# A change to a kernel

A Trainium2 kernel in raw Bass. Each change is traced through the code before it is run; then its result is given, and at the end why.

## The inputs

The reference program's inputs, by name, type and shape:

~~~text
x: float32 [2500, 256]
src: int32 [40000]
dst: int32 [40000]
edge_attr_256: float32 [40000, 256]
L0_gnn_W_l_f: float32 [128, 256]
L0_gnn_b_l_f: float32 [128]
L0_gnn_W_r_f: float32 [128, 256]
L0_gnn_W_l_b: float32 [128, 256]
L0_gnn_b_l_b: float32 [128]
L0_gnn_W_r_b: float32 [128, 256]
L0_gnn_gamma: float32 [256]
L0_gnn_beta: float32 [256]
L0_mix_wq: float32 [256, 256]
L0_mix_wk: float32 [256, 256]
L0_mix_wv: float32 [256, 256]
L0_mix_wo: float32 [256, 256]
L0_mix_bo: float32 [256]
L0_mix_ln_k_g: float32 [64]
L0_mix_ln_k_b: float32 [64]
L0_mix_ln_v_g: float32 [64]
L0_mix_ln_v_b: float32 [64]
L0_ffn_router_w: float32 [8, 256]
L0_ffn_w1: float32 [8, 256, 256]
L0_ffn_b1: float32 [8, 256]
L0_ffn_w2: float32 [8, 256, 256]
L0_ffn_b2: float32 [8, 256]
L1_gnn_W1: float32 [256, 256]
L1_gnn_b1: float32 [256]
L1_gnn_W2: float32 [256, 256]
L1_gnn_b2: float32 [256]
L1_mix_Wqkv: float32 [256, 768]
L1_mix_Wout: float32 [256, 256]
L1_mix_gamma: float32 [256]
L1_ffn_W1: float32 [256, 1024]
L1_ffn_b1: float32 [1024]
L1_ffn_Wg: float32 [1024, 8]
L1_ffn_bg: float32 [8]
L1_ffn_Wd: float32 [8, 1024, 256]
L1_ffn_bd: float32 [8, 256]
~~~

## The kernel

This version passes the check below. Parts that the changes do not touch are left out, as marked.

~~~python
import math
from contextlib import ExitStack, nullcontext
import concourse.bass as bass
from concourse import mybir
F32 = mybir.dt.float32
F16 = mybir.dt.float16
BF16 = mybir.dt.bfloat16
I32 = mybir.dt.int32
I16 = mybir.dt.int16
ALU = mybir.AluOpType
ACT = mybir.ActivationFunctionType
AX = mybir.AxisListType
NODES, DIM, EDGES = 2500, 256, 40000
P = 125
TILES = NODES // P
KB = DIM // 128
CHUNK = 4 * P
CHUNKS = NODES // CHUNK
EDGE_TILES = EDGES // P
BLOCKS, SET_BLOCKS, LANE_BLOCKS = -(-EDGES // 128), 8, 2
LANE, LANES_AT_ONCE = 32, 4
SETS = -(-BLOCKS // SET_BLOCKS)
LANES = SETS * LANES_AT_ONCE
# ... lines 24 to 29 stand in the diff
HEAD0, HEAD1 = DIM // HEADS0, DIM // HEADS1
LN_EPS = 1e-5
STRIP = 25
STRIPS = NODES // STRIP
# ... lines 34 to 39 left out
RECORDS, RECORD = EDGES // ALIGNED + 1, 128 + 128 + ALIGNED
HALF = DIM // 2
# ... lines 42 to 44 left out
def load_rows(engine, out, in_, sem):
    cut = P // 16 * 16
    engine.dma_start(out[:cut], in_[:cut]).then_inc(sem, 16)
    engine.dma_start(out[cut:P], in_[cut:P]).then_inc(sem, 16)
class Chain:
    def __init__(self, sem):
        self.sem, self.n = sem, 0
# ... lines 52 to 60 left out
    def sb(self, name, shape, dtype=F32, scope=None):
        return (scope or self.ctx).enter_context(self.nc.sbuf_tensor(name, shape, dtype))
    def ps(self, name, shape, dtype=F32, scope=None):
        return (scope or self.ctx).enter_context(self.nc.psum_tensor(name, shape, dtype))
    def sem(self, name, recycled=True):
        sem = self.free.pop() if self.free else self.ctx.enter_context(self.nc.semaphore(name))
        if recycled:
            self.used.append(sem)
        return sem
    def retire(self):
        done, self.used = self.used, []
# ... lines 72 to 75 left out
    for sem in semaphores:
# ... lines 77 to 98 left out
def layer_norm(p, c, name, x, xn, xn_T, measured_before=False):
# ... lines 100 to 105 left out
        turned = p.ps(f"{name}_turned", [128, 4, 512], scope=scope)
# ... lines 107 to 156 left out
        self.A, self.ident, self.wide = A, c.ident, wide
        G = self.GROUPS
        sb = lambda name, shape, dtype=F32: p.sb("ek_" + name, shape, dtype, scope)
        sem = lambda name, recycled=True: p.sem("ek_" + name, recycled)
# ... lines 161 to 167 left out
        late = adj[:, TILES - 5:, :].rearrange("p t n -> p (t n)")
# ... lines 169 to 187 left out
        self.places_turned, self.keys_turned_bank, self.turned = places[:, 0:WINDOWS], keys[:, 0:WINDOWS], keys[0:1, 0:P]
# ... lines 189 to 283 left out
def neighbour_sums(p, c, A, made_first, ek, adj, x, xn, xn_T, parts, sums, row_size, w_kv):
    nc = p.nc
    BATCHES, RING = 4, 4
# ... lines 287 to 291 left out
        sb = lambda n, shape, dtype=F32: p.sb(f"nm_{n}", shape, dtype, scope)
        sem = lambda n: p.sem(f"nm_{n}")
# ... lines 294 to 299 left out
        ident = sb("ident", [P, P], F16)
# ... lines 301 to 304 left out
        banks = p.ps("nm_banks", [128, 8, 512], scope=scope)
        acc, turned, total, projected = banks[:P, 0:2], banks[:P, 2:4].bitcast(F16), banks[:, 4:6], banks[:P, 6:8]
# ... lines 307 to 313 left out
        w_loaded, sized, w_turned, w_kept = sem("w_loaded"), sem("sized"), sem("w_turned"), sem("w_kept")
        projected_ready, high_ready, low_ready = sem("projected_ready"), sem("high_ready"), sem("low_ready")
        made, hot_ready, hot_used = sem("made"), sem("hot_ready"), sem("hot_used")
        pool_hot_ready, keys_ready = sem("pool_hot_ready"), sem("keys_ready")
        window_kept, turn_ready, turn_kept = sem("window_kept"), sem("turn_ready"), sem("turn_kept")
# ... lines 319 to 484 left out
                def project(t):
                    pe.wait_ge(copied, t + 1)
                    if t >= 2:
                        pe.wait_ge(low_ready, t - 1)
                    for k in range(KB):
                        last = nc.tensor.matmul(projected[:, t % 2, 0:DIM], xn_T[:, k, t * P:(t + 1) * P], w[:, k, :],
                                                start=(k == 0), stop=(k == KB - 1))
                    last.then_inc(projected_ready, 1)
# ... lines 493 to 590 left out
def general_sums(p, c, A, flag, parts, sums):
    nc = p.nc
    SUB, GROUP, BATCH = 2, 2, 4
    BLOCKS, GROUPS, BATCHES = EDGE_TILES // SUB, TILES // GROUP, TILES // BATCH
    W = HALF + 1
    with ExitStack() as scope:
        sb = lambda n, shape, dtype=F32: p.sb(f"gs_{n}", shape, dtype, scope)
        sem = lambda n: p.sem(f"gs_{n}")
# ... lines 599 to 607 left out
        rows = p.ps("gs_rows", [P, CHUNKS, 512], scope=scope)
        turned = p.ps("gs_turned", [P, 2, 512], F32, scope)
# ... lines 610 to 748 left out
    BANKS = 4
    SIDE = DIM + 1
    with ExitStack() as scope:
        sb = lambda name, shape, dtype=F32: p.sb("la_" + name, shape, dtype, scope)
# ... lines 753 to 768 left out
        projected = p.ps("la_projected", [P, BANKS, 512], scope=scope)
        vk = p.ps("la_vk", [128, KB, 512], scope=scope)
        product = p.ps("la_product", [128, KB, 512], scope=scope)
        sem = lambda n: p.sem("la_" + n)
        loaded, projected_ready, kept, squared, summed = sem("loaded"), sem("projected_ready"), sem("kept"), sem("squared"), sem("summed")
# ... lines 774 to 803 left out
                def project(t):
                    if t >= BANKS:
                        pe.wait_ge(kept, t - BANKS + 1)
                        pe.wait_ge(squared, t - BANKS + 1)
                    for k in range(KB):
                        last = nc.tensor.matmul(projected[:, t % BANKS, :], xn_T[:, k, t * P:(t + 1) * P], w_kv[:, k, :],
                                                start=(k == 0), stop=(k == KB - 1))
                    last.then_inc(projected_ready, 1)
# ... lines 812 to 930 left out
        self.A = A
        self.rows, self.columns = p.sb("sg_w_r", [128, KB, DIM], scope=scope), p.sb("sg_columns", [HALF, 3, 2], scope=scope)
        self.bo = p.sb("sg_bo", [P, DIM], scope=scope)
        self.w_loaded, self.loaded = p.sem("sg_w_loaded", False), p.sem("sg_loaded", False)
# ... lines 935 to 941 left out
    done = p.retire()
    with ExitStack() as scope:
        sb = lambda name, shape, dtype=F32: p.sb("sg_" + name, shape, dtype, scope)
        w_r, columns, bo, w_loaded, loaded = weights.rows, weights.columns, weights.bo, weights.w_loaded, weights.loaded
# ... lines 946 to 951 left out
        turned = p.ps("sg_turned", [HALF, 2, 512], scope=scope)
        mixed = p.ps("sg_mixed", [P, 2, 512], scope=scope)
        back = p.ps("sg_back", [P, 2, 512], scope=scope)
        sem = lambda n: p.sem("sg_" + n)
# ... lines 956 to 1081 left out
        self.A = A
# ... lines 1083 to 1096 left out
        sb = lambda name, shape, dtype=F32: p.sb("el_" + name, shape, dtype, scope)
        sem = lambda name: p.sem("el_" + name)
# ... lines 1099 to 1104 left out
        self.up_i, self.up, self.down = sb("up_i", [TILES, SETS], I32), sb("up", [TILES, SETS]), sb("down", [TILES, SETS])
        self.start_i, self.start, self.end = sb("start_i", [TILES, 1], I32), sb("start", [TILES, 1]), sb("end", [TILES, 1])
        self.limit_i, self.limit = sb("limit_i", [TILES, 1], I32), sb("limit", [TILES, 1])
        self.offset_i, self.offset = sb("offset_i", [128, 1], I32), sb("offset", [128, 1])
        self.first, self.stop, self.spread = sb("first", [TILES, 1]), sb("stop", [TILES, 1]), sb("spread", [TILES, 1])
        self.loaded, self.reduced, self.stored, self.spread_out = sem("loaded"), sem("reduced"), sem("stored"), sem("spread_out")
# ... lines 1111 to 1195 left out
        sb = lambda n, shape, dtype=F32: p.sb(f"{name}_{n}", shape, dtype, scope)
# ... lines 1197 to 1238 left out
    def __init__(self, p, c, scope, name, top, rows=P, before=None, number=None):
        self.nc, self.c, self.top, self.rows = p.nc, c, top, rows
        self.tiles = (top * NODES + EXPERTS * (rows - 1)) // rows
        sb = lambda n, shape, dtype=F32: p.sb(f"{name}_{n}", shape, dtype, scope)
        W = TILES * EXPERTS
        self.width = W
        self.earlier = sb("earlier", [P, P])
# ... lines 1246 to 1251 left out
        self.first = [sb(f"first{i}", [P, EXPERTS]) for i in range(2)]
# ... lines 1253 to 1257 left out
        self.before = p.ps(f"{name}_before", [P, top, W], scope=scope) if before is None else before
# ... lines 1259 to 1324 left out
class Origins:
    def __init__(self, p, scope, name, top, tiles):
        self.nc, self.top, self.tiles = p.nc, top, tiles
        sb = lambda n, shape, dtype=F32: p.sb(f"{name}_{n}", shape, dtype, scope)
# ... lines 1329 to 1338 left out
        self.late = sb("late", [128, tiles])
# ... lines 1340 to 1390 left out
    def scalar_steps(self, act):
        act.wait_ge(self.tiles_hot, 1)
        self.nc.scalar.activation(self.values[:, 0], self.hot_tile[:], ACT.Copy, scale=self.part[:]).then_inc(self.parted, 1)
    def tensor_steps(self, pe, found):
        nc, n = self.nc, self.top * TILES
        pe.wait_ge(self.parted, 2)
        for j in range(n):
            if j % 5 == 0:
# ... lines 1399 to 1405 stand in the diff
    with ExitStack() as scope:
        sb = lambda name, shape, dtype=F32: p.sb("mx_" + name, shape, dtype, scope)
        sem = lambda n, recycled=True: p.sem("mx_" + n, recycled)
        gate = Gate(p, scope, "mg", TOP)
        banks = p.ps("mx_banks", [128, 8, 512], scope=scope)
        by_choice = lambda n: banks[:P, n, 0:TOP * TILES * EXPERTS].rearrange("p (n w) -> p n w", n=TOP)
        way = Dispatch(p, c, scope, "md", TOP, 128, by_choice(1), by_choice(2))
        TILED = way.tiles
        origin = Origins(p, scope, "mo", TOP, TILED)
        found = banks[:, 3, 0:2 * TILED].rearrange("p (k t) -> p k t", k=2)
        logits = banks[:P, 0, 0:TILES * EXPERTS].rearrange("p (t e) -> p t e", e=EXPERTS)
        turned, up, back, down = banks[:, 0:2], banks[:, 2:4], banks[:, 4:6], banks[:, 6:8]
# ... lines 1418 to 1424 stand in the diff
        rows = sb("rows", [128, RING, DIM])
        rows_T = sb("rows_T", [128, 2, KB * 128])
# ... lines 1427 to 1433 stand in the diff
        turn_ready, turn_kept, up_ready, pre_ready, hidden_ready = (sem("turn_ready"), sem("turn_kept"), sem("up_ready"),
                                                                    sem("pre_ready"), sem("hidden_ready"))
        back_ready, back_kept, down_ready, result_ready = sem("back_ready"), sem("back_kept"), sem("down_ready"), sem("result_ready")
        written = [sem(f"written{u}", False) for u in range(RESULTS)]
        answered = [[sem(f"answered{n}_{q}") for q in range(CHUNKS)] for n in range(TOP)]
# ... lines 1439 to 1445 stand in the diff
            @block.sync
# ... lines 1447 to 1461 stand in the diff
                sp.wait_ge(stored, 32)
                sp.wait_ge(based, TILES)
                for q in range(CHUNKS):
                    for n in range(TOP):
# ... lines 1466 to 1471 stand in the diff
                way.pool_steps(pool)
                origin.pool_steps(pool)
                for t in range(TILES):
                    nc.gpsimd.tensor_tensor(x[:, t, :], x[:, t, :], xn[:, t, 0:DIM], ALU.add).then_inc(based, 1)
                pool.wait_ge(stored, 32)
                pool.wait_ge(origin.ready, 1)
                for i in range(TILED + RING):
                    if i < TILED:
                        if i >= RING:
                            pool.wait_ge(turn_ready, i - RING + 1)
                        nc.gpsimd.indirect_dma_start(
                            out=rows[:, i % RING, :], out_offset=None, in_=xn_rows, in_offset=bass.IndirectOffsetOnAxis(
                                ap=origin.node[:, i:i + 1].bitcast(mybir.dt.uint32), axis=0)).then_inc(got[i % RING], 16)
                    j = i - RING
                    if j >= 0:
                        pool.wait_ge(result_ready, j + 1)
                        nc.gpsimd.indirect_dma_start(out=answers, out_offset=bass.IndirectOffsetOnAxis(
                            ap=origin.number[:, j:j + 1].bitcast(mybir.dt.uint32), axis=0), in_=result[:, j % RESULTS, :],
                            in_offset=None, bounds_check=TOP * NODES - 1, oob_is_err=False).then_inc(written[j % RESULTS], 16)
            @block.tensor
            def _(pe):
                def turn(i):
                    pe.wait_ge(got[i % RING], 16 * (i // RING + 1))
                    if i >= 2:
                        pe.wait_ge(turn_kept, i - 1)
                    for k in range(KB):
                        last = nc.tensor.transpose(turned[:, i % 2, k * 128:(k + 1) * 128], rows[:, i % RING, k * 128:(k + 1) * 128], c.ident[:])
                    last.then_inc(turn_ready, 1)
                def raise_up(i, expert):
                    pe.wait_ge(turn_kept, i + 1)
                    if i >= 2:
                        pe.wait_ge(pre_ready, i - 1)
                    for k in range(KB):
                        last = nc.tensor.matmul(up[:, i % 2, 0:DIM], rows_T[:, i % 2, k * 128:(k + 1) * 128],
                                                w1[:, bass.ds(expert * (KB * DIM) + k * DIM, DIM)], start=(k == 0), stop=(k == KB - 1))
                    last.then_inc(up_ready, 1)
                def turn_back(i):
# ... lines 1509 to 1511 left out
                    for k in range(KB):
                        last = nc.tensor.transpose(back[:, i % 2, k * 128:(k + 1) * 128], hidden[:, i % 2, k * 128:(k + 1) * 128], c.ident[:])
                    last.then_inc(back_ready, 1)
                def bring_down(i, expert):
                    pe.wait_ge(back_kept, i + 1)
                    if i >= 2:
                        pe.wait_ge(result_ready, i - 1)
                    for k in range(KB):
# ... lines 1520 to 1525 stand in the diff
                        for q in range(first, last_chunk):
                            lane = q % 4 * LANE
                            last = nc.tensor.matmul(banks[lane:lane + LANE, 4 + q % 4, 0:CHUNK] if q < 4 else banks[0:LANE, 3, 0:CHUNK],
                                                    router[:, k, :], xn_T[:, k, q * CHUNK:(q + 1) * CHUNK], start=(k == 0), stop=(k == KB - 1))
                            if k == KB - 1:
                                last.then_inc(routed, 1)
                for q in range(CHUNKS):
                    pe.wait_ge(logits_kept, q + 1)
# ... lines 1534 to 1541 stand in the diff
                for i in range(-3, TILED):
                    if i + 3 < TILED:
                        turn(i + 3)
                    if 0 <= i + 2 < TILED:
                        experts[(i + 2) % 3] = owner(pe, i + 2)
                        raise_up(i + 2, experts[(i + 2) % 3])
                    if 0 <= i + 1 < TILED:
# ... lines 1549 to 1554 stand in the diff
                    act.wait_ge(routed, q + 1)
                    lane = q % 4 * LANE
# ... lines 1557 to 1564 stand in the diff
                            act.wait_ge(up_ready, i + 2)
                        act.wait_ge(turn_ready, i + 4)
                        nc.scalar.activation(rows_T[:, (i + 3) % 2, :], turned[:, (i + 3) % 2, 0:KB * 128], ACT.Copy).then_inc(turn_kept, 1)
# ... lines 1568 to 1573 stand in the diff
                def then(instruction):
                    chain.tick(instruction)
# ... lines 1576 to 1587 left out
                dve.wait_ge(w_loaded, WEIGHTS * 16)
                experts = {}
                for i in range(-3, TILED):
                    if 0 <= i + 2 < TILED:
# ... lines 1592 to 1596 left out
                        nc.vector.tensor_tensor(hidden[:, m % 2, :], up[:, m % 2, 0:DIM], b1[:, bass.ds(experts[m % 3] * DIM, DIM)],
                                                ALU.add).then_inc(pre_ready, 1)
                    if 0 <= i + 1 < TILED:
# ... lines 1600 to 1603 left out
                        nc.vector.tensor_copy(hidden_T[:, m % 2, :], back[:, m % 2, 0:KB * 128]).then_inc(back_kept, 1)
                    if i >= 0:
                        dve.wait_ge(down_ready, i + 1)
                        if i >= RESULTS:
                            dve.wait_ge(written[i % RESULTS], 16 * (i // RESULTS))
                        nc.vector.tensor_tensor(result[:, i % RESULTS, :], down[:, i % 2, 0:DIM], b2[:, bass.ds(experts[i % 3] * DIM, DIM)],
                                                ALU.add).then_inc(result_ready, 1)
                dve.wait_ge(based, TILES)
                def measure(t):
                    dve.wait_ge(added, (t + 1) * TOP)
                    nc.vector.bn_stats(c.stats[:, t * 6:(t + 1) * 6], x[:, t, :])
                for t in range(TILES):
                    for n in range(TOP):
# ... lines 1617 to 1619 left out
                        nc.vector.scalar_tensor_tensor(x[:, t, :], answer[n][:, t, :], gate.best[n][:, t:t + 1], x[:, t, :],
                                                       ALU.mult, ALU.add).then_inc(added, 1)
                    if t >= 1:
# ... lines 1623 to 1633 stand in the diff
    with ExitStack() as scope:
        sb = lambda name, shape: p.sb("nf_" + name, shape, scope=scope)
        mean, var, half, std = (sb(n, [P, TILES]) for n in ("mean", "var", "half", "std"))
        rows = sb("rows", [P, TILES, DIM])
        turned = p.ps("nf_turned", [128, BANKS, 512], scope=scope)
        projected = p.ps("nf_projected", [P, BANKS, 512], scope=scope)
        sem = lambda n: p.sem("nf_" + n)
        chain = Chain(sem("chain"))
        var_ready, std_ready, normed, transposed = sem("var_ready"), sem("std_ready"), sem("normed"), sem("transposed")
        copied, ready, kept, stored = sem("copied"), sem("ready"), sem("kept"), sem("stored")
        s = c.stats[:].rearrange("p (t k) -> p k t", k=6)
        with nc.Block() as block:
# ... lines 1646 to 1652 stand in the diff
                              rows[:, q * SIZE:(q + 1) * SIZE, :], stored)
                others.sync(sp)
                clear(sp, done)
                sp.wait_ge(stored, 32 * PARTS)
            @block.vector
            def _(dve):
                def add_bias(t):
                    dve.wait_ge(ready, t + 1)
                    nc.vector.tensor_tensor(rows[:, t, :], projected[:, t % BANKS, 0:DIM], b[:], ALU.add).then_inc(kept, 1)
# ... lines 1662 to 1681 left out
            def _(pe):
                def project(t):
                    pe.wait_ge(copied, t + 1)
                    if t >= BANKS:
                        pe.wait_ge(kept, t - BANKS + 1)
                    for k in range(KB):
                        last = nc.tensor.matmul(projected[:, t % BANKS, 0:DIM], xn_T[:, k, t * P:(t + 1) * P], w[:, k, :],
                                                start=(k == 0), stop=(k == KB - 1))
                    last.then_inc(ready, 1)
# ... lines 1691 to 1711 left out
class Attention:
    KEYS, PEAK, PAIRS_AT, SCALE = TILES // 2, TILES // 2, TILES // 2 + 1, 3 * TILES - 8
# ... lines 1714 to 1718 left out
        self.ident, self.zero = c.ident, c.zero
        self.x, self.xn, self.xn_T, self.in_degree, self.w = x, xn, xn_T, in_degree, w
        sb = lambda name, shape, dtype=F32: p.sb("at_" + name, shape, dtype, scope)
        sem = lambda n: p.sem("at_" + n)
# ... lines 1723 to 1729 left out
        self.bank = p.ps("at_bank", [128, 3, 512], scope=scope)
# ... lines 1731 to 1742 left out
        nc, bank, xn_T, w = self.nc, self.bank, self.xn_T, self.w
# ... lines 1744 to 1767 left out
        n, second = divmod(u - self.PAIRS_AT, 2)
# ... lines 1769 to 1819 left out
        nc, x, xn, bank, w, chain = self.nc, self.x, self.xn, self.bank, self.w, self.chain
# ... lines 1821 to 1837 left out
        t, late = divmod(u - self.PAIRS_AT - 1, 2)
# ... lines 1839 to 1905 left out
    def scalar(self, act, u, h):
        nc, xn, bank = self.nc, self.xn, self.bank
# ... lines 1908 to 1912 left out
        t, late = divmod(u - self.PAIRS_AT - 1, 2)
# ... lines 1914 to 1917 left out
        if 0 <= t < TILES:
# ... lines 1919 to 1927 left out
            if late and h == 0:
                act.wait_ge(self.k_less, t + 1)
                nc.scalar.activation(xn[:, t, 0:DIM], xn[:, t, 0:DIM], ACT.Exp).then_inc(self.k_exped, 1)
# ... lines 1931 to 1937 left out
        if self.OUTS < u <= self.OUTS + TILES // 2 and h == 0:
            for t in (2 * (u - self.OUTS) - 2, 2 * (u - self.OUTS) - 1):
                act.wait_ge(self.out_ready, t + 1)
                act.wait_ge(self.correlated, TILES)
                nc.scalar.activation(xn[:, t, 0:DIM], bank[:P, t % 3, 0:DIM], ACT.Copy).then_inc(self.out_kept, 1)
# ... lines 1943 to 1955 stand in the diff
        gathered = sb("gathered", [128, GATHERED, DIM])
# ... lines 1957 to 1961 left out
        projected = p.ps("em_projected", [128, BANKS, 2, DIM], scope=scope)
        lane_sum = p.ps("em_lane_sum", [128, 512], scope=scope)
        total = p.ps("em_total", [P, 512], scope=scope)
        got = [sem(f"got{u}", False) for u in range(GATHERED)]
        numbered, ordered = sem("numbered"), sem("ordered")
        projected_ready, pre_ready, hidden_ready = sem("projected_ready"), sem("pre_ready"), sem("hidden_ready")
# ... lines 1968 to 1970 left out
        def pair_slots(k):
            at, n = slots(k // SET_PAIRS).start + 2 * (k % SET_PAIRS), len(blocks_of(k))
            return hidden[:, at:at + n, :]
        with nc.Block() as block:
# ... lines 1975 to 1982 stand in the diff
                for n in range(BLOCKS):
                    if n >= GATHERED:
                        pool.wait_ge(pre_ready, (n - GATHERED) // 2 + 1)
                    nc.gpsimd.indirect_dma_start(
                        out=gathered[:, n % GATHERED, :], out_offset=None, in_=table, in_offset=bass.IndirectOffsetOnAxis(
                            ap=lanes.which[:, n:n + 1].bitcast(mybir.dt.uint32), axis=0)).then_inc(got[n % GATHERED], 16)
# ... lines 1989 to 2000 stand in the diff
                def sum_lanes(s):
# ... lines 2002 to 2014 left out
                def sum_tiles(s):
                    for t in tiles_after(s):
                        first = pe.value_load(lanes.firsts[0:1, t, 0:1], min_val=0, max_val=SETS - TILE_SETS)
# ... lines 2018 to 2021 left out
                        for k in range(TILE_SETS):
                            last = nc.tensor.matmul(total[:, 0:DIM], tile_hot[:, t % 2, k, :],
                                                    part[:, bass.ds(first + k, 1), :].rearrange("p a d -> p (a d)"),
                                                    start=(k == 0), stop=(k == TILE_SETS - 1))
# ... lines 2026 to 2032 stand in the diff
                        sum_lanes(s - 1)
# ... lines 2034 to 2041 left out
            def _(dve):
                def tile_hots(s):
                    for t in tiles_after(s):
                        first = dve.value_load(lanes.firsts[0:1, t, 0:1], min_val=0, max_val=SETS - TILE_SETS)
# ... lines 2046 to 2055 left out
                for s in range(SETS):
                    if s >= 2:
                        dve.wait_ge(lane_summed, s - 1)
                    at = slice(s * LANES_AT_ONCE, (s + 1) * LANES_AT_ONCE)
                    nc.vector.tensor_tensor(hot[:, s % 2], order[:, 0:LANE].unsqueeze(1).broadcast_to([128, SET_BLOCKS, LANE]),
                                            lanes.place[:, at, :].rearrange("p l b -> p (l b)").unsqueeze(2)
                                            .broadcast_to([128, SET_BLOCKS, LANE]), ALU.is_equal).then_inc(hot_ready, 1)
# ... lines 2063 to 2073 stand in the diff
                    if s >= 1:
# ... lines 2075 to 2077 left out
            def _(act):
                def keep_lanes(s):
                    act.wait_ge(lane_summed, s + 1)
                    nc.scalar.activation(part[:, s, :], lane_sum[:, 0:DIM], ACT.Copy).then_inc(lane_kept, 1)
                def keep_tiles(s):
                    for t in tiles_after(s):
                        act.wait_ge(tile_summed, t + 1)
                        nc.scalar.activation(hidden_sum[:, t, :], total[:, 0:DIM], ACT.Copy).then_inc(tile_kept, 1)
# ... lines 2086 to 2100 left out
def general_messages(p, c, A, lanes, w1, table, hidden_sum):
    nc = p.nc
    with ExitStack() as scope:
        sb = lambda name, shape, dtype=F32: p.sb("gm_" + name, shape, dtype, scope)
        sem = lambda n: p.sem("gm_" + n)
        order = sb("order", [128, NODES], I16)
        attr = sb("attr", [128, SET_BLOCKS * DIM])
        which = sb("which", [128, 1], I32)
        gathered, hidden = sb("gathered", [128, DIM]), sb("hidden", [128, DIM])
        hot = sb("hot", [128, TILES, P])
        projected = p.ps("gm_projected", [128, 512], scope=scope)
        total = p.ps("gm_total", [P, 4, 512], scope=scope)
        made, loaded, copied, passed, got = sem("made"), sem("loaded"), sem("copied"), sem("passed"), sem("got")
        projected_ready, pre_ready, hidden_ready = sem("projected_ready"), sem("pre_ready"), sem("hidden_ready")
# ... lines 2115 to 2189 left out
    done = p.retire()
# ... lines 2191 to 2193 left out
        turned = p.ps("ms_turned", [128, 2, 512], scope=scope)
# ... lines 2195 to 2240 left out
class EdgeWeights:
    LOADS = 5
    def __init__(self, p, A, scope):
        self.A = A
        self.qkv, self.out = p.sb("at_w", [128, KB, 3 * DIM], scope=scope), p.sb("at_w_out", [128, KB, DIM], scope=scope)
        self.second = p.sb("em_w2", [128, KB, DIM], scope=scope)
        self.b2, self.gamma = p.sb("em_b2", [P, DIM], scope=scope), p.sb("at_gamma", [P, DIM], scope=scope)
        self.loaded = p.sem("at_loaded")
    def sync(self, sp):
        A, by_block = self.A, lambda a: a.rearrange("(k p) n -> p k n", p=128)
        sp.dma_start(self.qkv[:], by_block(A["Wqkv"])).then_inc(self.loaded, 16)
        sp.dma_start(self.out[:], by_block(A["Wout"])).then_inc(self.loaded, 16)
# ... lines 2253 to 2259 stand in the diff
        hidden_sum = p.sb("hidden_sum", [P, TILES, DIM], scope=scope)
        w = EdgeWeights(p, A, scope)
# ... lines 2262 to 2271 stand in the diff
    nc = p.nc
    HB = HIDDEN // 128
    RECORD = HIDDEN + DIM + 1
    STAGES, RING, RESULTS, HALVES = 4, 6, 4, 2 * TILES
    LAST = TILES - 4
    with ExitStack() as scope:
# ... lines 2278 to 2280 left out
        banks = p.ps("oe_banks", [128, 8, 512], scope=scope)
# ... lines 2282 to 2286 left out
        up, down, gated_bank = banks[:, 0:2], banks[:, 0:2], banks[:, 2]
        logits = banks[:P, 3, 0:TILES * EXPERTS].rearrange("p (t e) -> p t e", e=EXPERTS)
        turned = banks[:, 4:8]
        table = nc.dram_tensor("oe_table", [NODES, RECORD], F32).ap()
        w1 = sb("w1", [128, KB, HIDDEN])
        wg = sb("wg", [128, HB, LANE])
        fold = sb("fold", [128, EXPERTS])
        b1 = sb("b1", [128, HB])
# ... lines 2295 to 2297 left out
        logits_T = sb("logits_T", [128, 2, CHUNK])
        result = sb("result", [128, RESULTS, DIM])
        xn_T = xn_T_flat[:].rearrange("p (k n) -> p k n", k=KB)
        rows = hidden[:, 0:RING * RECORD].rearrange("p (u d) -> p u d", d=RECORD)
        rows_T = xn_T_flat[:, 0:4 * HIDDEN].rearrange("p (u n) -> p u n", n=HIDDEN)
# ... lines 2303 to 2526 left out
def gps_layers(nc, A, out, upto=99):
    with ExitStack() as ctx:
# ... lines 2529 to 2532 left out
        xn_T_flat, xn_T = xn_T, xn_T[:].rearrange("p (k n) -> p k n", k=KB)
# ... lines 2534 to 2543 left out
        done = p.sem("done")
# ... lines 2545 to 2549 left out
def graph_layers(p, c, A, state, x, xn, xn_T, graph, upto):
    nc = p.nc
    made_first = Constants(p, c)
    in_degree = p.sb("in_degree", [P, TILES], scope=graph)
    lanes = EdgeLanes(p, A, graph)
    with ExitStack() as layer0:
# ... lines 2556 to 2568 left out
        if upto >= 1:
            linear_attention(p, c, A, x, xn_T, mixer, reloaded, lanes, w_kv, own)
            sage_and_mix(p, c, x, xn_T, sums, row_size, in_degree, mixer, reloaded, lanes, own)
    if upto >= 2:
# ... lines 2573 to 2581 stand in the diff
    keep = lambda a: np.ascontiguousarray(np.asarray(a))
    longer = lambda name, n, fill: np.concatenate([keep(i[name]), np.full(n - EDGES, fill, keep(i[name]).dtype)])
    attr = np.concatenate([keep(i["edge_attr_256"]), np.zeros((BLOCKS * 128 - EDGES, DIM), np.float32)])
# ... lines 2585 to 2627 left out
~~~

## The check

Each version is built for the chip and then run in the instruction-level simulator with its race detector on. The run must end, and the outputs must be finite and agree with the reference within bounds. A version can fail by a data race, a semaphore race, a deadlock, NaN or inf, wrong values, a read of memory that it has not written, or a refusal by the build. The simulator fills memory that was never written with NaN and refuses most reads of bytes that still belong to an earlier tile. The race detector takes semaphore waits and drains, with what follows from them, as order. Queue order serves between TensorE's matmuls and transposes, except in the row-tile case below; on another engine it does not order a compute instruction's write after an earlier compute instruction's read, whatever the distance. It also counts as data races, when nothing orders them, two engines on one PSUM bank and 32-partition quadrant, reads included; two matmuls from different row tiles of one tiling mode into one bank and quadrant; and two Pool instructions in which different Q7 cores both read or both write the same 16 partitions, the cores being counted from each operand's start partition. A wait on an engine's compute instruction covers its earlier compute instructions. Most reads of SBUF or PSUM bytes last written under another tensor's name are refused, padding included.

## Change 1, to the kernel above

~~~diff
--- before.py
+++ after.py
@@ -24,6 +24,7 @@
 TILE_SETS, LAST_SET = 4, 3
 ATTR_RING = 8
 PAIRS, SET_PAIRS = -(-BLOCKS // 2), SET_BLOCKS // 2
+EARLY = [6 * i + 2 for i in range(26)]
 HEADS0, HEADS1, EXPERTS, HIDDEN = 4, 8, 8, 1024
 ROW = 2 * DIM + 3
 SHARE, NUMBER = 2 * DIM + 1, 2 * DIM + 2
@@ -1399,7 +1400,7 @@
                 pe.wait_ge(self.rows_hot, j // 5 + 1)
             last = nc.tensor.matmul(found, self.hot_row[:, j, :], self.values[:, :, j, :], start=(j == 0), stop=(j == n - 1))
         last.then_inc(self.found, 1)
-def mixture(p, c, A, state, x, xn, xn_T, first_w, first_b):
+def mixture(p, c, A, state, x, xn, xn_T, first_w, first_b, early):
     nc = p.nc
     TOP, RING, RESULTS = 2, 6, 4
     done = p.retire()
@@ -1418,7 +1419,6 @@
         xn_rows = nc.dram_tensor("mx_xn_rows", [NODES, DIM], F32).ap()
         answers = nc.dram_tensor("mx_answers", [TOP * NODES, DIM], F32).ap()
         router = sb("router", [128, KB, LANE])
-        logits_T = sb("logits_T", [EXPERTS, NODES])
         w1 = sb("w1", [128, EXPERTS * KB * DIM])
         w2 = sb("w2", [128, EXPERTS * KB * DIM])
         b1, b2 = sb("b1", [128, EXPERTS * DIM]), sb("b2", [128, EXPERTS * DIM])
@@ -1427,7 +1427,16 @@
         hidden = sb("hidden", [128, 2, DIM])
         hidden_T = sb("hidden_T", [128, 2, KB * 128])
         result = sb("result", [128, RESULTS, DIM])
-        answer = [xn[:, :, 0:DIM], sb("answer", [P, TILES, DIM])[:]]
+        second = sb("answer", [P, TILES, DIM])
+        answer = [xn[:, :, 0:DIM], second[:]]
+        logits_T = second[0:EXPERTS].rearrange("p t d -> p (t d)")[:, 0:NODES]
+        ATTRS, KEPT = 4, 2
+        BEFORE, COUNTED, FOUND, LOOPED = 3, 10, 12, 23
+        pair_attr, pair_row = sb("pair_attr", [128, ATTRS, 2 * DIM]), sb("pair_row", [128, KEPT, 2, DIM])
+        pair_loaded = [sem(f"pair_loaded{u}") for u in range(ATTRS)]
+        pair_stored = [sem(f"pair_stored{u}") for u in range(KEPT)]
+        first_loaded, pair_ready, pair_kept = sem("first_loaded"), sem("pair_ready"), sem("pair_kept")
+        pair_bank = lambda i: banks[:, 4 + 2 * (i % 2):6 + 2 * (i % 2), DIM:2 * DIM]
         cleared, router_loaded, w_loaded, stored = sem("cleared"), sem("router_loaded"), sem("w_loaded"), sem("stored")
         routed, logits_kept, logits_ready, based = sem("routed"), sem("logits_kept"), sem("logits_ready"), sem("based")
         got = [sem(f"got{u}", False) for u in range(RING)]
@@ -1439,7 +1448,7 @@
         added = sem("added")
         by_block = lambda a: a.rearrange("(k p) n -> p k n", p=128)
         by_expert = lambda a: a.rearrange("e n -> (e n)").partition_broadcast(128)
-        WEIGHTS = 2 * EXPERTS + 4
+        WEIGHTS = 2 * EXPERTS + 3
         def owner(engine, i):
             return engine.value_load(way.owner[0:1, i:i + 1], min_val=0, max_val=EXPERTS - 1)
         with nc.Block() as block:
@@ -1447,15 +1456,33 @@
             def _(sp):
                 sp.wait_ge(cleared, 1)
                 sp.dma_start(router[:, :, 0:EXPERTS], by_block(A["router_T"])).then_inc(router_loaded, 16)
-                load_rows(sp, xn_rows.rearrange("(t p) d -> p t d", p=P), xn[:, :, 0:DIM], stored)
-                for e in range(EXPERTS):
+                def load_pair(i):
+                    if i < len(EARLY):
+                        if i >= ATTRS:
+                            sp.wait_ge(pair_ready, i - ATTRS + 1)
+                        s, j = EARLY[i] // SET_PAIRS, EARLY[i] % SET_PAIRS
+                        sp.dma_start(pair_attr[:, i % ATTRS, :], A["edge_attr_sets"][s][:, j * 2 * DIM:(j + 1) * 2 * DIM]).then_inc(pair_loaded[i % ATTRS], 16)
+                def store_pair(i):
+                    sp.wait_ge(pair_kept, i + 1)
+                    sp.dma_start(early[i], pair_row[:, i % KEPT].rearrange("p n d -> p (n d)")).then_inc(pair_stored[i % KEPT], 16)
+                def load_expert(e):
                     mine = slice(e * KB * DIM, (e + 1) * KB * DIM)
                     sp.dma_start(w1[:, mine].rearrange("p (k n) -> p k n", k=KB), by_block(A["ffn0_w1"][e])).then_inc(w_loaded, 16)
                     sp.dma_start(w2[:, mine].rearrange("p (k n) -> p k n", k=KB), by_block(A["ffn0_w2"][e])).then_inc(w_loaded, 16)
+                sp.dma_start(first_w[:], by_block(A["gnn1_W1"])).then_inc(first_loaded, 16)
+                for i in range(ATTRS):
+                    load_pair(i)
+                load_rows(sp, xn_rows.rearrange("(t p) d -> p t d", p=P), xn[:, :, 0:DIM], stored)
+                for e in range(EXPERTS // 2):
+                    load_expert(e)
                 sp.dma_start(b1[:], by_expert(A["ffn0_b1"])).then_inc(w_loaded, 16)
                 sp.dma_start(b2[:], by_expert(A["ffn0_b2"])).then_inc(w_loaded, 16)
-                sp.dma_start(first_w[:], by_block(A["gnn1_W1"])).then_inc(w_loaded, 16)
                 sp.dma_start(first_b[:], A["gnn1_b1"].partition_broadcast(P)).then_inc(w_loaded, 16)
+                for i in range(LOOPED):
+                    load_pair(i + ATTRS)
+                    store_pair(i)
+                    if i < EXPERTS // 2:
+                        load_expert(EXPERTS // 2 + i)
                 clear(sp, done)
                 for u in range(RESULTS):
                     sp.wait_ge(written[u], len(range(u, TILED, RESULTS)) * 16)
@@ -1466,6 +1493,10 @@
                         load_rows(sp, answer[n][:, q * 4:(q + 1) * 4, :],
                                   answers[n * NODES + q * CHUNK:n * NODES + (q + 1) * CHUNK, :]
                                   .rearrange("(t p) d -> p t d", p=P), answered[n][q])
+                for i in range(LOOPED, len(EARLY)):
+                    store_pair(i)
+                for u in range(KEPT):
+                    sp.wait_ge(pair_stored[u], 16 * (len(EARLY) // KEPT))
             @block.gpsimd
             def _(pool):
                 gate.pool_steps(pool)
@@ -1520,6 +1551,20 @@
                         last = nc.tensor.matmul(down[:, i % 2, 0:DIM], hidden_T[:, i % 2, k * 128:(k + 1) * 128],
                                                 w2[:, bass.ds(expert * (KB * DIM) + k * DIM, DIM)], start=(k == 0), stop=(k == KB - 1))
                     last.then_inc(down_ready, 1)
+                def project_block(i, n):
+                    if n == 0:
+                        pe.wait_ge(pair_loaded[i % ATTRS], 16 * (i // ATTRS + 1))
+                        if i >= 2:
+                            pe.wait_ge(pair_kept, i - 1)
+                    for f in range(KB):
+                        last = nc.tensor.matmul(pair_bank(i)[:, n, :], pair_attr[:, i % ATTRS, (n * KB + f) * 128:(n * KB + f + 1) * 128],
+                                                first_w[:, f, :], start=(f == 0), stop=(f == KB - 1))
+                    if n == 1:
+                        last.then_inc(pair_ready, 1)
+                def project_pairs(first, end):
+                    for i in range(first, end):
+                        for n in range(2):
+                            project_block(i, n)
                 pe.wait_ge(router_loaded, 16)
                 for first, last_chunk in ((0, 4), (4, CHUNKS)):
                     for k in range(KB):
@@ -1534,8 +1579,12 @@
                     for t in range(q * 4, (q + 1) * 4):
                         last = nc.tensor.transpose(logits[:, t, :], logits_T[:, t * P:(t + 1) * P], c.ident[:EXPERTS, :EXPERTS])
                     last.then_inc(logits_ready, 1)
+                pe.wait_ge(first_loaded, 16)
+                project_pairs(0, BEFORE)
                 way.tensor_steps(pe, gate)
+                project_pairs(BEFORE, COUNTED)
                 origin.tensor_steps(pe, found)
+                project_pairs(COUNTED, FOUND)
                 pe.wait_ge(origin.ready, 1)
                 pe.wait_ge(w_loaded, WEIGHTS * 16)
                 experts = {}
@@ -1549,6 +1598,9 @@
                         turn_back(i + 1)
                     if i >= 0:
                         bring_down(i, experts[i % 3])
+                    if i % 2 == 1 and 0 < i < 4 * (LOOPED - FOUND):
+                        project_block(FOUND + i // 4, i // 2 % 2)
+                project_pairs(LOOPED, len(EARLY))
             @block.scalar
             def _(act):
                 for q in range(CHUNKS):
@@ -1557,8 +1609,17 @@
                     nc.scalar.activation(logits_T[:, q * CHUNK:(q + 1) * CHUNK],
                                          banks[lane:lane + EXPERTS, 4 + q % 4, 0:CHUNK] if q < 4 else banks[0:EXPERTS, 3, 0:CHUNK],
                                          ACT.Copy).then_inc(logits_kept, 1)
+                def keep_pair(i):
+                    act.wait_ge(pair_ready, i + 1)
+                    if i >= KEPT:
+                        act.wait_ge(pair_stored[i % KEPT], 16 * (i // KEPT))
+                    nc.scalar.activation(pair_row[:, i % KEPT], pair_bank(i), ACT.Copy).then_inc(pair_kept, 1)
                 gate.scalar_steps(act)
+                for i in range(COUNTED - 1):
+                    keep_pair(i)
                 origin.scalar_steps(act)
+                for i in range(COUNTED - 1, FOUND):
+                    keep_pair(i)
                 for i in range(-3, TILED):
                     if i + 3 < TILED:
                         if i + 3 >= 2:
@@ -1568,6 +1629,10 @@
                     if 0 <= i + 2 < TILED:
                         act.wait_ge(pre_ready, i + 3)
                         nc.scalar.activation(hidden[:, i % 2, :], hidden[:, i % 2, :], ACT.Gelu).then_inc(hidden_ready, 1)
+                    if i % 4 == 0 and 0 < i <= 4 * (LOOPED - FOUND):
+                        keep_pair(FOUND + i // 4 - 1)
+                for i in range(LOOPED, len(EARLY)):
+                    keep_pair(i)
             @block.vector
             def _(dve):
                 chain = Chain(sem("chain"))
@@ -1623,11 +1688,14 @@
                         measure(t - 1)
                 measure(TILES - 1)
     p.reuse(done)
-def load_attributes(sp, A, attr, attr_loaded, k):
+def load_attributes(sp, A, early, attr, attr_loaded, k):
+    if k in EARLY:
+        sp.dma_start(attr[:, k % ATTR_RING, :], early[EARLY.index(k)]).then_inc(attr_loaded[k % ATTR_RING], 16)
+        return
     s, j = k // SET_PAIRS, k % SET_PAIRS
     source = A["edge_attr_sets"][s][:, j * 2 * DIM:(j + 1) * 2 * DIM] if s < SETS - 1 else A["edge_attr_tail"]
     sp.dma_start(attr[:, k % ATTR_RING, 0:2 * DIM if s < SETS - 1 else DIM], source).then_inc(attr_loaded[k % ATTR_RING], 16)
-def normalise_to_first(p, c, A, x, xn, xn_T, w, b, attr, attr_loaded, table, others, done):
+def normalise_to_first(p, c, A, x, xn, xn_T, w, b, early, attr, attr_loaded, table, others, done):
     nc = p.nc
     BANKS, PARTS = 4, 5
     SIZE = TILES // PARTS
@@ -1646,7 +1714,7 @@
             @block.sync
             def _(sp):
                 for k in range(ATTR_RING):
-                    load_attributes(sp, A, attr, attr_loaded, k)
+                    load_attributes(sp, A, early, attr, attr_loaded, k)
                 for q in range(PARTS):
                     sp.wait_ge(kept, (q + 1) * SIZE)
                     load_rows(sp, table[q * SIZE * P:(q + 1) * SIZE * P, :].rearrange("(t p) d -> p t d", p=P),
@@ -1943,13 +2011,14 @@
         if u == self.NORM and h == 1:
             act.wait_ge(self.var_ready, 1)
             nc.scalar.activation(self.std[:], self.var[:], ACT.Sqrt).then_inc(self.std_ready, 1)
-def edge_messages(p, c, A, lanes, w1, attr, attr_loaded, table, hidden_sum, attention):
+def edge_messages(p, c, A, lanes, w1, early, attr, attr_loaded, table, hidden_sum, attention):
     nc = p.nc
     GATHERED, HIDDEN_RING, BANKS = 12, 2, 3
     pairs_of = lambda s: range(s * SET_PAIRS, min((s + 1) * SET_PAIRS, PAIRS))
     blocks_of = lambda k: range(2 * k, min(2 * k + 2, BLOCKS))
     last_set = lambda t: min(SETS - 1, 2 * t + LAST_SET)
     tiles_after = lambda s: [t for t in range(TILES) if last_set(t) == s]
+    late = [k for k in range(PAIRS) if k not in EARLY]
     with ExitStack() as scope:
         sb = lambda name, shape, dtype=F32: p.sb("em_" + name, shape, dtype, scope)
         sem = lambda n, recycled=True: p.sem("em_" + n, recycled)
@@ -1975,8 +2044,11 @@
             @block.sync
             def _(sp):
                 for k in range(ATTR_RING, PAIRS):
-                    sp.wait_ge(projected_ready, k - ATTR_RING + 1)
-                    load_attributes(sp, A, attr, attr_loaded, k)
+                    if k - ATTR_RING in EARLY:
+                        sp.wait_ge(pre_ready, k - ATTR_RING + 1)
+                    else:
+                        sp.wait_ge(projected_ready, late.index(k - ATTR_RING) + 1)
+                    load_attributes(sp, A, early, attr, attr_loaded, k)
             @block.gpsimd
             def _(pool):
                 nc.gpsimd.iota(order_i[:], [[1, P]], base=0, channel_multiplier=0).then_inc(numbered, 1)
@@ -1989,12 +2061,13 @@
             @block.tensor
             def _(pe):
                 def project(k):
+                    m = late.index(k)
                     pe.wait_ge(attr_loaded[k % ATTR_RING], (k // ATTR_RING + 1) * 16)
-                    if k >= BANKS:
-                        pe.wait_ge(pre_ready, k - BANKS + 1)
+                    if m >= BANKS:
+                        pe.wait_ge(pre_ready, late[m - BANKS] + 1)
                     for n in blocks_of(k):
                         for f in range(KB):
-                            last = nc.tensor.matmul(projected[:, k % BANKS, n % 2, :],
+                            last = nc.tensor.matmul(projected[:, m % BANKS, n % 2, :],
                                                     attr[:, k % ATTR_RING, (n % 2 * KB + f) * 128:(n % 2 * KB + f + 1) * 128], w1[:, f, :],
                                                     start=(f == 0), stop=(f == KB - 1))
                     last.then_inc(projected_ready, 1)
@@ -2026,7 +2099,8 @@
                         last.then_inc(tile_summed, 1)
                 for s in range(SETS):
                     for k in pairs_of(s):
-                        project(k)
+                        if k not in EARLY:
+                            project(k)
                         if k % SET_PAIRS == 1:
                             attention.tensor(pe, 2 * s)
                     if s >= 1:
@@ -2063,11 +2137,16 @@
                     for k in pairs_of(s):
                         if s >= HIDDEN_RING and k == pairs_of(s)[0]:
                             dve.wait_ge(lane_summed, s - HIDDEN_RING + 1)
-                        dve.wait_ge(projected_ready, k + 1)
+                        width, at = len(blocks_of(k)), 2 * k % GATHERED
+                        if k in EARLY:
+                            dve.wait_ge(attr_loaded[k % ATTR_RING], (k // ATTR_RING + 1) * 16)
+                            rows = attr[:, k % ATTR_RING, :].rearrange("p (n d) -> p n d", n=2)
+                        else:
+                            dve.wait_ge(projected_ready, late.index(k) + 1)
+                            rows = projected[:, late.index(k) % BANKS, 0:width, :]
                         for n in blocks_of(k):
                             dve.wait_ge(got[n % GATHERED], 16 * (n // GATHERED + 1))
-                        width, at = len(blocks_of(k)), 2 * k % GATHERED
-                        nc.vector.tensor_tensor(pair_slots(k), projected[:, k % BANKS, 0:width, :], gathered[:, at:at + width, :],
+                        nc.vector.tensor_tensor(pair_slots(k), rows, gathered[:, at:at + width, :],
                                                 ALU.add).then_inc(pre_ready, 1)
                         if s < SETS - 1:
                             attention.vector(dve, k // 2, k % 2)
@@ -2253,7 +2332,7 @@
         sp.dma_start(self.second[:], by_block(A["gnn1_W2"])).then_inc(self.loaded, 16)
         sp.dma_start(self.b2[:], A["gnn1_b2"].partition_broadcast(P)).then_inc(self.loaded, 16)
         sp.dma_start(self.gamma[:], A["mix1_gamma"].partition_broadcast(P)).then_inc(self.loaded, 16)
-def layer1(p, c, A, x, xn, xn_T, lanes, in_degree, w1, b1):
+def layer1(p, c, A, x, xn, xn_T, lanes, in_degree, w1, b1, early):
     table = p.nc.dram_tensor("edge_table", [NODES, DIM], F32).ap()
     done = p.retire()
     with ExitStack() as scope:
@@ -2262,10 +2341,10 @@
         with ExitStack() as edges:
             attr = p.sb("em_attr", [128, ATTR_RING, 2 * DIM], scope=edges)
             attr_loaded = [p.sem(f"em_attr_loaded{u}") for u in range(ATTR_RING)]
-            normalise_to_first(p, c, A, x, xn, xn_T, w1, b1, attr, attr_loaded, table, w, done)
+            normalise_to_first(p, c, A, x, xn, xn_T, w1, b1, early, attr, attr_loaded, table, w, done)
             p.reuse(done)
             attention = Attention(p, c, x, xn, xn_T, in_degree, w, edges)
-            edge_messages(p, c, A, lanes, w1, attr, attr_loaded, table, hidden_sum, attention)
+            edge_messages(p, c, A, lanes, w1, early, attr, attr_loaded, table, hidden_sum, attention)
         general_messages(p, c, A, lanes, w1, table, hidden_sum)
         node_messages(p, c, x, hidden_sum, w)
 def one_expert(p, c, A, state, xn_T_flat, out):
@@ -2573,9 +2652,10 @@
         layer_norm(p, c, "ln1", x, xn, xn_T, measured_before=True)
         first_w = p.sb("em_w1", [128, KB, DIM], scope=graph)
         first_b = p.sb("em_b1", [P, DIM], scope=graph)
-        mixture(p, c, A, state, x, xn, xn_T, first_w, first_b)
+        early = nc.dram_tensor("em_early", [len(EARLY), 128, 2 * DIM], F32).ap()
+        mixture(p, c, A, state, x, xn, xn_T, first_w, first_b, early)
     if upto >= 3:
-        layer1(p, c, A, x, xn, xn_T, lanes, in_degree, first_w, first_b)
+        layer1(p, c, A, x, xn, xn_T, lanes, in_degree, first_w, first_b, early)
 def laid_out(i):
     import numpy as np
     turn = lambda a: np.ascontiguousarray(np.asarray(a).T)
~~~

### Trace

1. Hunks in order.
- `EARLY` = 2, 8, ..., 152: 26 pair indices.
- `mixture` takes `early`; the tensor `logits_T` is removed and becomes a view of `second` (`mx_answer`), partitions 0:8, columns 0:2500.
- New `pair_attr` [128, 4, 512], `pair_row` [128, 2, 2, 256]; semaphores `pair_loaded[4]`, `pair_stored[2]`, `first_loaded`, `pair_ready`, `pair_kept`; `pair_bank(i)` = banks 4:6 (even i) or 6:8 (odd i), columns 256:512.
- `WEIGHTS` falls from 20 to 19; `first_w` moves to `first_loaded`.
- Sync: `load_pair`, `store_pair`, `load_expert`, a loop over 23, a tail of stores.
- Tensor: `project_block` before, inside and after the expert loop.
- Scalar: `keep_pair` before, inside and after the expert loop.
- `load_attributes`, `normalise_to_first`, `edge_messages`, `layer1`, `graph_layers`: `early` passed on, `late` indices, DVE reads `attr` for early pairs.

2. Constants. TILED = (2·2500 + 8·127)//128 = 47, so i runs −3..46. `w_loaded` counts 16 expert loads plus b1, b2, first_b = 19, matching `WEIGHTS`. BLOCKS = 313, PAIRS = 157, SETS = 40. Pair 152 has s = 38 < 39, so every early pair is a full pair. The count closes.

3. Who loads each pair? The prologue runs `for i in range(ATTRS): load_pair(i)`, pairs 0..3. The loop `for i in range(LOOPED): load_pair(i + ATTRS)` reaches i + 4 = 26; `if i < len(EARLY)` drops 26, so pairs 4..25 load. `pe.wait_ge(pair_loaded[i % ATTRS], 16 * (i // ATTRS + 1))` for pair 25 asks slot 1 for 112: pairs 1, 5, ..., 25 are seven loads. A slot is refilled only after `pair_ready >= i - 3`, so one DMA per semaphore is in flight.

4. Early phase: does a cycle form? PE projects 0..2, runs `way.tensor_steps`, projects 3..9, runs `origin.tensor_steps`, projects 10, 11. Pair 2 waits `pair_kept >= 1`, which ACT gives after `gate.scalar_steps`; those lines are left out. ACT keeps 0..8, then `origin.scalar_steps`; keep 8 needs pair 8, which PE issues before `origin.tensor_steps` waits on `parted`. Pair 9 needs `pair_kept >= 8`, given before that point. Experts 4..7 load at sync trips 0..3, after `pair_kept >= 4`, long before `pe.wait_ge(w_loaded, ...)`. Nothing printed closes a cycle here.

5. Do the pair matmuls in the prologue meet the router's readers of banks 4..7? ACT reads `banks[lane:lane + EXPERTS, 4 + q % 4, 0:CHUNK]`, and PE has already passed `pe.wait_ge(logits_kept, q + 1)` for all five q before `project_pairs(0, BEFORE)`. Ordered.

6. Expert loop, which pair goes where. `project_block(FOUND + i // 4, i // 2 % 2)` runs at odd i in 1..43: i = 1 gives (12, 0), i = 3 gives (12, 1), i = 5 gives (13, 0), i = 43 gives (22, 1). With `pair_bank(i)[:, n, :]`, (12, 0) writes bank 4, (12, 1) bank 5, (13, 0) bank 6, (13, 1) bank 7. ACT runs `keep_pair(FOUND + i // 4 - 1)` at i = 4, 8, ..., 44: pairs 12..22, each reading two banks on all 128 partitions. The same banks hold `back = banks[:, 4:6]` and `down = banks[:, 6:8]`, at columns 0:256. The columns are disjoint, but the Trainium skill, "PSUM — Partial Sum Buffer", states that two engines on one bank and quadrant collide at disjoint columns too, reads against reads included.

7. PE write (12, 0) to bank 4 at trip 1: is DVE clear of bank 4? DVE reads `back[:, m % 2, 0:KB * 128]` for even m from bank 4. In trip 1 PE issues `turn_back(2)` into bank 4, which increments `back_ready` to 3, then `bring_down(1)`, which waits only `pe.wait_ge(back_kept, i + 1)`, that is 2, covering copies m = 0 and 1. Then `project_block(12, 0)` waits on `pair_loaded[0]` and `pair_kept >= 11`. The DVE copy of m = 2 becomes free as soon as `turn_back(2)` ends and increments `back_kept` to 3. PE first waits for 3 in `bring_down(2)`, one trip later. The copy waits on a PE instruction earlier than the pair matmuls, since it must follow `turn_back(2)` and no increment of PE lies on (12, 0). The later increments `turn_ready`, `up_ready` of trip 2 are not waited on by DVE before that copy in its trip 1: its `pre_ready` add there is m = 3, needing `up_ready >= 4`, from PE trip 1, ahead of the pair block. The lines 1592 to 1596 and 1600 to 1603 are left out, but a wait for later PE work there is not implied by any printed count. So the matmul into bank 4 and the DVE read of bank 4 have no order in either direction: a bank conflict.

8. Could earlier pairs already clash? Pair 11 is kept before ACT enters its loop. `turn_back(0)` needs `hidden_ready` from ACT's loop, so banks 4..7 see loop traffic only after keep 11. The first conflict is therefore the one in step 7.

9. ACT's `keep_pair(12)` at trip 4 reads banks 4 and 5 after `pair_ready >= 13` (PE trip 3). The Gelu just before it, for m = 6, releases `turn_back(6)` into bank 4 with no wait on `pair_kept`. DVE copies of m = 5 from bank 5 are likewise unordered with this read. For odd pairs the same holds against `bring_down` and the `result` add on banks 6 and 7. These are further conflicts of the same kind.

10. Accumulation bits. Each pair block is two consecutive matmuls with `start=(f == 0)`, and no group in the bank is open across it; `start` clears bits, not data, so values in columns 0:256 survive.

11. `logits_T` inside `second`: 2500 of 5120 columns, written by ACT before PE reads it. The later `load_rows` into `answer[1]` follows `written`, far downstream of the transposes. It is ordered.

12. Stores. `keep_pair(i)` waits `pair_stored[i % 2] >= 16 * (i // 2)`. `keep_pair(25)` needs store 23, which sync issues after the `written` waits; those depend on the expert loop, not on keeps 23..25. The last wait asks 16·13 = 208 on each slot, and each slot gets 13 stores. No hang, and `early` has landed before the block ends.

13. Space: 8 KiB + 4 KiB added, 10,000 bytes removed, a net 2,288 bytes; the total cannot be formed from the printed lines.

14. `edge_messages`. For k = 2, DVE waits `attr_loaded[2] >= 16` and adds `attr` to `gathered`, both from partition 0. The refill at k = 10 waits `pre_ready >= 3`. `late` starts 0, 1, 3, 4: k = 4 has m = 3, bank 0, waiting `pre_ready >= late[0] + 1 = 1`. `projected_ready` counts only late pairs, as `late.index(k) + 1` expects. These waits close.

15. Forecast. Counts, loads and the edge phase close. The placement of `pair_bank` in banks 4..7 puts PE writes and ACT reads beside DVE reads of `back` and `down` with no wait between them, first at `project_block(12, 0)` against the copy of `back[:, 0]` for m = 2. The detector judges by waits, so this should be reported on any schedule. The version is expected to fail by a PSUM bank race.

Verdict before the run: it fails with a data race (chance of passing: 5 in 100).

### Result

The version failed with a data race.

~~~text
PsumBankConflict: PSUM bank conflict (core 0): DVE READ(mx_banks) and the earlier PE WRITE(mx_banks) both use PSUM bank 4, partitions 0-31, and nothing orders them: the earlier instruction is PE instruction #3023 and engine DVE is only synchronized with PE instructions through #3019.
Prior Instruction I-8267 :  PE Matmult out=[dt.float32@mx_banks_set+2304:[[4096, 128], [1, 256]]] in=[dt.float32@em_w1_set+256:[[512, 128], [1, 256]], dt.float32@mx_pair_attr_set+128:[[2048, 128], [1, 128]]] start_tensor_calc=False stop_tensor_calc=True tile_size=(128, 128) tile_position=(0, 0) 
Current Instruction I-10691 : DVE TensorCopy wait:S[nm_w_kept]>=1 out=[dt.float32@mx_hidden_T_set:[[512, 128], [1, 256]]] in=[dt.float32@mx_banks_set+2048:[[4096, 128], [1, 256]]]  update:S[nm_projected_ready]++1
~~~

## Trying a fix

Step 7: PE #3023 is `project_block(12, 0)`, second matmul, bank 4 column 256; DVE, synchronized through #3019, copies `back` for m = 2. Steps 6 and 9 extend this. In the loop, pairs need `turned`'s banks, read only by ACT, kept before the next `turn`; pair 23 must avoid `down`.

~~~diff
--- before.py
+++ after.py
@@ -1437,5 +1437,7 @@
         pair_stored = [sem(f"pair_stored{u}") for u in range(KEPT)]
         first_loaded, pair_ready, pair_kept = sem("first_loaded"), sem("pair_ready"), sem("pair_kept")
-        pair_bank = lambda i: banks[:, 4 + 2 * (i % 2):6 + 2 * (i % 2), DIM:2 * DIM]
+        def pair_bank(i):
+            at = 4 + 2 * (i % 2) if i < FOUND else 0 if i < LOOPED else 4 * (i % 2)
+            return banks[:, at:at + 2, DIM:2 * DIM]
         cleared, router_loaded, w_loaded, stored = sem("cleared"), sem("router_loaded"), sem("w_loaded"), sem("stored")
         routed, logits_kept, logits_ready, based = sem("routed"), sem("logits_kept"), sem("logits_ready"), sem("based")
@@ -1591,4 +1593,6 @@
                 for i in range(-3, TILED):
                     if i + 3 < TILED:
+                        if i % 4 == 0 and 0 < i < 4 * (LOOPED - FOUND):
+                            pe.wait_ge(pair_kept, FOUND + i // 4)
                         turn(i + 3)
                     if 0 <= i + 2 < TILED:
@@ -1599,6 +1603,6 @@
                     if i >= 0:
                         bring_down(i, experts[i % 3])
-                    if i % 2 == 1 and 0 < i < 4 * (LOOPED - FOUND):
-                        project_block(FOUND + i // 4, i // 2 % 2)
+                    if i % 4 >= 2 and 0 < i < 4 * (LOOPED - FOUND):
+                        project_block(FOUND + i // 4, i % 2)
                 project_pairs(LOOPED, len(EARLY))
             @block.scalar
@@ -1630,6 +1634,6 @@
                         act.wait_ge(pre_ready, i + 3)
                         nc.scalar.activation(hidden[:, i % 2, :], hidden[:, i % 2, :], ACT.Gelu).then_inc(hidden_ready, 1)
-                    if i % 4 == 0 and 0 < i <= 4 * (LOOPED - FOUND):
-                        keep_pair(FOUND + i // 4 - 1)
+                    if i % 4 == 3 and 0 < i < 4 * (LOOPED - FOUND):
+                        keep_pair(FOUND + i // 4)
                 for i in range(LOOPED, len(EARLY)):
                     keep_pair(i)
~~~

At trips 2 and 3 modulo 4, bank `i % 2` is free because `raise_up(i + 2)` waited for its `turned` copy. ACT keeps the pair in the same trip 3, before PE's next `turn`, so the new wait closes no cycle. Pairs 23 and 25 use banks 4 and 5 after `back_kept` reaches 47; pair 24 uses banks 0 and 1. Remaining risk: left-out waits, and a fault in the edge phase not yet reached. Chance of passing: 84 in 100.

The patched version passed the check.

The patched version passed, so the `mx_banks` conflict is gone; it was not run on a chip. The patch cures the fault: inside the loop, pair matmuls and `keep_pair` leave DVE's banks. It gives up the overlap of alternating pair banks there, since PE waits on `pair_kept` before `turn` at trips 4, 8, ..., 40. The tail mapping for pairs 23 to 25 was not tested alone. The try says that the pairs need `turned`'s banks, which is too strict: by the rule, waits that order each pair of accesses by two engines in banks 4 to 7 would also serve.

## Why change 1 failed

The rule is in the Trainium skill, "PSUM — Partial Sum Buffer": two engines on one bank and quadrant need an order, even at disjoint columns. Before the change, the expert loop wrote bank 4 only in `turn_back`, and no ACT instruction of that loop read banks 4 to 7.

By the same page, a chip raises `PSUM_COLLISION` and mostly returns wrong reads when the accesses overlap (not run).

The trace in hindsight. Step 7 decided it: the bank and the two engines match the message, which does not name `back_kept`; that missing count rests on the code.

Step 4 is false in "Experts 4..7 load at sync trips 0..3, after `pair_kept >= 4`". Expert 4 + i follows `pair_kept >= i + 1`, so only expert 7 needs 4. This did not affect the forecast.

Steps 4, 7, 8 and 9 rested partly on left-out lines: the gate steps, DVE's waits, and the waits of `turn_back`. The message settles step 7's doubt, since DVE is synchronized only through #3019.

Step 9's further conflicts around `keep_pair` were not reported. The patched version lacks them, because pairs 12 to 22 now use banks 0 and 1, which DVE does not read in that loop, and the wait on `pair_kept` puts ACT's read of them before PE's next `turn`.

To carry over. When a change puts a new access, such as a matmul output, into the free columns of a PSUM bank that a running loop already uses, list every engine that touches that bank. Then find, from waits or drains and what follows from them, an order for each pair of accesses that two different engines make to the same 32-partition quadrant. Disjoint columns do not separate them.
